# A change to a kernel

A Trainium2 kernel in raw Bass. Each change is traced through the code before it is run; then its result is given, and at the end why.

## The inputs

From the reference program:

~~~python
kernel_name = 'mk_early_fusion_d1_tok_img768_r4_259458'
~~~

The reference program's inputs, by name, type and shape:

~~~text
x: float32 [8, 3, 224, 224]
txt: float32 [8, 128, 192]
L0_tok_w: float32 [192, 768]
L0_tok_b: float32 [192]
L0_tok_cls_token: float32 [1, 1, 192]
L0_tok_pos_embedding: float32 [1, 730, 192]
L0_attn_W1: float32 [192, 384]
L0_attn_b1: float32 [384]
L0_attn_W2: float32 [192, 384]
L0_attn_b2: float32 [384]
L0_attn_conv_w: float32 [384, 1, 4]
L0_attn_conv_b: float32 [384]
L0_attn_Wf: float32 [384, 192]
L0_attn_bf: float32 [192]
L0_attn_A: float32 [384, 16]
L0_attn_WB: float32 [384, 16]
L0_attn_bB: float32 [16]
L0_attn_WC: float32 [384, 16]
L0_attn_bC: float32 [16]
L0_attn_WD: float32 [384, 384]
L0_attn_bD: float32 [384]
L0_attn_Dvec: float32 [384]
L0_ffn_phi: float32 [192, 64, 1]
L0_ffn_scale: float32 [1]
L0_ffn_w1: float32 [64, 192, 768]
L0_ffn_b1: float32 [64, 768]
L0_ffn_w2: float32 [64, 768, 192]
L0_ffn_b2: float32 [64, 192]
~~~

## The kernel

This version passes the check below. Parts that the changes do not touch are left out, as marked.

~~~python
from contextlib import ExitStack
import concourse.bass as bass
from concourse import mybir
F32 = mybir.dt.float32
F32R = mybir.dt.float32r
ALU = mybir.AluOpType
ACT = mybir.ActivationFunctionType
AX = mybir.AxisListType
B = 8
P = 128
D = 192
HALF = D // 2
HID = 384
CT = HID // P
TAPS = 4
GRID = 27
NPATCH = GRID * GRID
NIMG = NPATCH + 1
NTXT = 128
SEQ = NIMG + NTXT
BLOCKS = (GRID + 1) * GRID
CH = 3
TILES = 7
TOK = TILES * P
LASTP = NPATCH - 5 * P
CLS = 5 * P + LASTP
TXT0 = 6 * P
SPLIT = 430
LSPLIT = TOK // 2
EXP = 64
FF = 768
KJ = FF // P
GROUP = 8
NG = EXP // GROUP
PAIRS = GROUP // 2
# ... lines 36 to 42 stand in the diff
SEG = ((0, NIMG), (TXT0, TOK))
def now(x):
    return x() if callable(x) else x
def build(nc, xp, txt, wt, tb, cls, pos, w1, w2, chan, wf, bf, phi, scale, ew1, eb1, ew2, eb2, out):
    with ExitStack() as ctx:
        def sb(name, shape, dt=F32):
            return ctx.enter_context(nc.sbuf_tensor(name, shape, dt))
        def sem(name):
            return ctx.enter_context(nc.semaphore(name))
        H = sb("H", [P, B, TILES, D])
# ... lines 53 to 55 left out
        ident = sb("ident", [P, P])
# ... lines 57 to 59 left out
        stage_lo = nc.alloc_sbuf_tensor_at("stage_lo", [P, EARLY, UNIT], F32, offset=stage_lo_at)
        base = stage_lo_at + EARLY * UNIT * 4
        end = now(nc.sbuf_usable_end)
        def arena():
            at = [base]
            def take(name, shape, dt=F32):
                size = 4
                for n in shape[1:]:
                    size *= n
                t = nc.alloc_sbuf_tensor_at(name, shape, dt, offset=at[0])
# ... lines 70 to 104 stand in the diff
        sd1 = one("sd1", [P, TILES])
        rs1 = one("rs1", [P, TILES])
# ... lines 107 to 131 left out
        SEL = two("SEL", [P, 96])
        YS = two("YS", [P, PAIRS, 2 * D])
        YB = two("YB", [P, B, D])
        low_lo = nc.alloc_sbuf_tensor_at("low_lo", [P, EARLY, UNIT], F32R, offset=stage_lo_at)
        low_hi = nc.alloc_sbuf_tensor_at("low_hi", [P, SLOTS - EARLY, UNIT], F32R, offset=base)
        def stage(s):
            return stage_lo[:, s, :] if s < EARLY else stage_hi[:, s - EARLY, :]
        def low(s):
            return low_lo[:, s, :] if s < EARLY else low_hi[:, s - EARLY, :]
        PS = ctx.enter_context(nc.psum_tensor("PS", [P, 8, 512], F32))
        def bank(i):
            return PS[:, i, :]
        def slot(first, t):
            return PS[:, first + t // 2 % 2, (t % 2) * 256:(t % 2) * 256 + D]
# ... lines 146 to 160 stand in the diff
        xb_done = [sem("xb_done0"), sem("xb_done1")]
        xb_used = [sem("xb_used0"), sem("xb_used1")]
        le_ready, max_ready, exp_done, pad_done, rec_done, d_ready = (sem(n) for n in ("le_ready", "max_ready", "exp_done", "pad_done", "rec_done", "d_ready"))
# ... lines 164 to 180 stand in the diff
        def hold(eng, held):
            eng.sem_inc(held, 1)
        def load_w1(sp, s, e0):
            dst = stage(s).rearrange("p (k h) -> p k h", k=3)
            sp.dma_start(dst[:, 0:2, :], ew1[bass.ds(e0, 2), 0:P, :].rearrange("e d h -> d e h")).then_inc(staged[s], 16)
            sp.dma_start(dst[0:64, 2, :], ew1[bass.ds(e0, 1), P:D, :].rearrange("e d h -> (e d) h")).then_inc(staged[s], 16)
            sp.dma_start(dst[64:P, 2, :], ew1[bass.ds(e0 + 1, 1), P:D, :].rearrange("e d h -> (e d) h")).then_inc(staged[s], 16)
        def load_w2(sp, s, e0):
            dst = stage(s).rearrange("p (c e n) -> p c e n", c=3, e=2)
# ... lines 190 to 195 stand in the diff
                n_const = [0]
                def const(dst, src):
                    sp.dma_start(dst, src).then_inc(in_const, 16)
                    n_const[0] += 1
                def load_x(b):
# ... lines 201 to 208 stand in the diff
                sp.dma_start(TBb[:, :], tb.unsqueeze(0).broadcast_to([P, D])).then_inc(in_pos, 16)
                sp.dma_start(CB[0:LASTP, :], tb.unsqueeze(0).broadcast_to([LASTP, D])).then_inc(in_pos, 16)
                sp.dma_start(CB[LASTP:LASTP + 1, :], cls).then_inc(in_pos, 16)
                const(H[:, :, 6, :], txt.rearrange("b p d -> p b d"))
                const(W12[:, :, 0:HID], w1.rearrange("(s q) h -> q s h", s=2))
                const(W12[:, :, HID:2 * HID], w2.rearrange("(s q) h -> q s h", s=2))
                const(CHAN[:, :, :], chan)
                const(Wf[:, :, :], wf.rearrange("(c p) d -> p c d", p=P))
                const(BF[:, :], bf.unsqueeze(0).broadcast_to([P, D]))
                const(PHI[:, :, :], phi.rearrange("(s q) n o -> q s (n o)", s=2))
                const(SC[:, :], scale.unsqueeze(0).broadcast_to([HALF, 1]))
                const(b1T[:, :, :], eb1)
                const(b2e[:, :], eb2)
# ... lines 222 to 232 stand in the diff
                nc.gpsimd.memset(ident[:, :], 0.0).then_inc(id_ready, 1)
                nc.gpsimd.memset(A[:, :, 0:TAPS - 1], 0.0).then_inc(a_pad, 1)
                nc.gpsimd.memset(AG[:, :, CLS + 1:TXT0], 0.0).then_inc(a_pad, 1)
                pool.wait_ge(id_ready, 1)
                nc.gpsimd.affine_select(out=ident[:, :], in_=ident[:, :], compare_op=ALU.not_equal, fill=1.0,
                                        base=0, pattern=[[-1, P]], channel_multiplier=1).then_inc(id_ready, 1)
                nc.gpsimd.memset(ones[:, :], 1.0).then_inc(id_ready, 1)
                pool.wait_ge(in_const, N_CONST)
                def add_bf(b):
                    pool.wait_ge(norm1, b * TILES + TILES)
# ... lines 243 to 268 left out
            def _(pe):
                def embed(b):
                    pe.wait_ge(in_x, b * 16 + 16)
                    for t in range(6):
                        m = P if t < 5 else LASTP
                        if t % 2 == 0:
                            wait(pe, emb_used, b * 3 + t // 4)
                        for c in range(CH):
                            for r in range(2):
                                at = r * GRID + t * P
                                mm = nc.tensor.matmul(slot(E_BANK, t)[0:m], X[:, c, at:at + m], Wt[:, c, r, :],
# ... lines 280 to 295 stand in the diff
                        c, half = i // 2, i % 2
# ... lines 297 to 304 stand in the diff
                    for t in range(TILES):
                        if t % 2 == 0:
                            wait(pe, wf_used, b * 4 + (t // 2 - 1))
                        for c in range(CT):
                            mm = nc.tensor.matmul(slot(F_BANK, t), AG[:, c, t * P:(t + 1) * P], Wf[:, c, :],
                                                  start=(c == 0), stop=(c == CT - 1))
# ... lines 311 to 348 stand in the diff
                def inputs_turn(s):
                    pe.wait_ge(xs_ready, s * 2)
                    pe.wait_ge(xb_used[0], uses_inputs(s))
                    hold(pe, held_pe)
# ... lines 353 to 368 stand in the diff
                        norm2_rows(b)
                    mixer_in(b, 2, 4)
                    if before:
                        logits(b)
                    mixer_in(b, 4, 6)
# ... lines 374 to 388 stand in the diff
                with pe.Fori(1, B - 1) as b:
                    step(b, True, True)
# ... lines 391 to 394 left out
                softmax_turns(B)
                inputs(B)
                inputs_turn(B)
            @block.scalar
            def _(act):
# ... lines 400 to 419 stand in the diff
                        wait(act, conv_done, b * CT)
                    for i in range(first, last):
                        c, half = i // 2, i % 2
                        lo, hi = (0, SPLIT) if half == 0 else (SPLIT, SEQ)
                        act.wait_ge(w_done, b * 12 + (i + 1))
                        nc.scalar.activation(A[:, c, TAPS - 1 + lo:TAPS - 1 + hi], bank(W_BANK + i % 2)[:, 0:hi - lo], ACT.Identity,
                                             bias=CHAN[:, c, TAPS + 1:TAPS + 2]).then_inc(a_ready, 1)
                        act.wait_ge(a_ready, b * 6 + (i + 1))
                        act.sem_inc(w_used, 1)
# ... lines 429 to 432 left out
                def keep_g(b):
                    for c in range(CT):
                        bias = CHAN[:, c, TAPS + 2:TAPS + 3]
                        act.wait_ge(w_done, b * 12 + (6 + 2 * c + 1))
                        src = bank(W_BANK)
                        nc.scalar.activation(AG[:, c, CLS:CLS + 1], src[:, 0:1], ACT.Silu, bias=bias)
                        nc.scalar.activation(AG[:, c, 0:SPLIT - 1], src[:, 1:SPLIT], ACT.Silu, bias=bias).then_inc(w_used, 1)
                        act.wait_ge(w_done, b * 12 + (6 + 2 * c + 2))
                        src = bank(W_BANK + 1)
                        nc.scalar.activation(AG[:, c, SPLIT - 1:NPATCH], src[:, 0:NIMG - SPLIT], ACT.Silu, bias=bias)
                        nc.scalar.activation(AG[:, c, TXT0:TOK], src[:, NIMG - SPLIT:SEQ - SPLIT], ACT.Silu, bias=bias).then_inc(w_used, 1)
                        act.wait_ge(w_used, b * 12 + (6 + 2 * c + 2))
                        act.sem_inc(g_ready, 1)
                def silu_conv(b):
                    for c in range(CT):
                        act.wait_ge(conv_done, b * CT + (c + 1))
# ... lines 449 to 459 stand in the diff
                    act.sem_inc(xb_used[0], 1)
                def root2_(b):
                    act.wait_ge(var2, b * 2 + 2)
# ... lines 463 to 478 stand in the diff
                def dispatch_exp(s):
                    act.wait_ge(max_ready, s * 4)
                    for i, (lo, hi) in enumerate(SEG):
# ... lines 482 to 490 stand in the diff
                    if before:
                        keep_x2t(b)
                    keep_a(b, 2, 4)
# ... lines 494 to 508 stand in the diff
                    if after:
                        keep_xnt(b + 1)
# ... lines 511 to 521 left out
            def _(dve):
                def row(b, t):
# ... lines 524 to 530 stand in the diff
                    for q in range(3):
                        wait(dve, emb_used, b * 3 + q)
                        dve.wait_ge(emb_done, b * 3 + (q + 1))
                        if q < 2:
                            nc.vector.tensor_tensor(rows(b, q), both(E_BANK, q), PB[:, 2 * q:2 * q + 2, :], ALU.add).then_inc(emb_used, 1)
                        else:
# ... lines 537 to 542 stand in the diff
                    dve.wait_ge(stats1, b * TILES + TILES)
                    hold(dve, held_dve)
                    for t in range(TILES):
                        nc.vector.bn_aggr(mv1[:, t, :], st1[:, t, :]).then_inc(mean1, 1)
                    dve.wait_ge(mean1, b * TILES + TILES)
# ... lines 548 to 556 stand in the diff
                        wait(dve, ag_ready, b * 9 + (3 * c - 6))
                        cv = CV[:, c, :]
                        nc.vector.tensor_scalar(cv, A[:, c, 0:SEQ], CHAN[:, c, 0:1], None, ALU.mult).then_inc(tap_done, 1)
                        for k in range(1, TAPS):
# ... lines 561 to 567 stand in the diff
                            nc.vector.bn_stats(st2[:, t, :], row(b, t)).then_inc(stats2, 1)
                    for q in range(4):
                        wait(dve, wf_used, b * 4 + q)
                        dve.wait_ge(wf_done, b * 4 + (q + 1))
                        if q < 3:
                            nc.vector.tensor_tensor(rows(b, q), both(F_BANK, q), rows(b, q), ALU.add).then_inc(wf_used, 1)
                        else:
                            nc.vector.tensor_tensor(row(b, 6), slot(F_BANK, 6), row(b, 6), ALU.add).then_inc(wf_used, 1)
                        if q > 0:
                            stats(2 * q - 2, 2 * q - 1)
                    dve.wait_ge(wf_used, b * 4 + 4)
                    hold(dve, held_dve)
                    stats(6)
                    dve.wait_ge(stats2, b * TILES + TILES)
                    hold(dve, held_dve)
                    for t in range(TILES):
                        nc.vector.bn_aggr(mv2[:, t, :], st2[:, t, :]).then_inc(mean2, 1)
# ... lines 585 to 590 stand in the diff
                    nc.vector.tensor_tensor(nr2[:, :], sd2[:, 1, :], rs2[:, :], ALU.mult).then_inc(len2, 1)
                    dve.wait_ge(len2, b * 5 + 2)
                    nc.vector.tensor_scalar(nq2[:, :], nr2[:, :], EPS_L2, None, ALU.max).then_inc(len2, 1)
                    dve.wait_ge(len2, b * 5 + 3)
                    nc.vector.reciprocal(ri2[:, :], nq2[:, :]).then_inc(len2, 1)
# ... lines 596 to 602 stand in the diff
                def dispatch_max(s):
                    dve.wait_ge(le_ready, s * 2)
                    for i, (lo, hi) in enumerate(SEG):
                        nc.vector.reduce_max(mx2[EXP:P, i:i + 1], LE[EXP:P, lo:hi], AX.X).then_inc(max_ready, 1)
# ... lines 607 to 609 left out
                    nc.vector.tensor_scalar(nmx[EXP:P, :], mxa[EXP:P, :], -1.0, None, ALU.mult).then_inc(max_ready, 1)
                def dispatch_scale(s):
# ... lines 612 to 615 left out
                    dve.wait_ge(rec_done, s * 2)
# ... lines 617 to 623 stand in the diff
                    nc.vector.tensor_tensor(CS[:, :, :], src, rmx[:, :].unsqueeze(2).broadcast_to([P, TILES, EXP]), ALU.subtract).then_inc(cs_ready, 1)
                    dve.wait_ge(cs_ready, s * 1)
                    dve.sem_inc(xb_used[0], 1)
                def combine_sum(s):
                    dve.wait_ge(ce_ready, s * 1)
                    nc.vector.reduce_sum(rsm[:, :], CE[:, :, 0:EXP], AX.X).then_inc(rsum_done, 1)
# ... lines 630 to 636 stand in the diff
                def keep_xt(s):
                    dve.wait_ge(xb_done[0], uses_inputs(s) + 1)
                    nc.vector.tensor_copy(XT[:, :, bass.ds(s - 1, 1), :].rearrange("p h o n -> p h (o n)"),
                                          bank(X_BANK)[:, 0:2 * EXP].rearrange("p (h n) -> p h n", h=2)).then_inc(xb_used[0], 1)
                dve.wait_ge(in_pos, 6 * 16)
                nc.vector.tensor_tensor(PB[:, 0:5, :], PB[:, 0:5, :], TBb[:, :].unsqueeze(1).broadcast_to([P, 5, D]), ALU.add).then_inc(pos_ready, 1)
# ... lines 643 to 648 stand in the diff
                nc.vector.reciprocal(pn[:, :], pr[:, :]).then_inc(phi_rec, 1)
                dve.wait_ge(phi_rec, 1)
                nc.vector.tensor_scalar(pr[:, :], pn[:, :], SC[:, 0:1], None, ALU.mult).then_inc(phi_sc, 1)
                dve.wait_ge(phi_sc, 1)
# ... lines 653 to 674 stand in the diff
                with dve.Fori(1, B - 1) as b:
# ... lines 676 to 683 left out
        hi_done, lo_done, w_spent = sem("hi_done"), sem("lo_done"), sem("w_spent")
# ... lines 685 to 701 left out
        with nc.Block() as block:
            @block.sync
            def _(sp):
                def load(g, p, second):
                    k = unit_w2(g, p) if second else unit_w1(g, p)
                    wait(sp, w_spent, k * 3 - 21)
                    if second:
# ... lines 709 to 717 stand in the diff
                    for p in range(PAIRS):
                        load(g, p, False)
                        load(g, p, True)
                for p in range(PAIRS):
                    load(NG, p, True)
            @block.gpsimd
            def _(pool):
# ... lines 725 to 732 left out
                def send(g):
                    for p in range(PAIRS):
                        pool.wait_ge(ys_ready, g * PAIRS + (p + 1))
                        for k in range(2):
                            e = 2 * p + k
                            for r in range(2):
                                n = g * GROUP + e + EXP * r
                                dst = YB[n:n + 1, :, :]
# ... lines 741 to 746 left out
            def _(pe):
                def first(g, p):
# ... lines 749 to 752 left out
                    for c in range(3):
# ... lines 754 to 756 left out
                        for n in range(2):
                            cols = slice(n * HID, (n + 1) * HID)
                            for i, w in enumerate((WH[:, ring, cols], low(s)[:, c * CHUNK + n * HID:c * CHUNK + (n + 1) * HID])):
                                mm = nc.tensor.matmul(bank(H_BANK + n)[:, 0:HID], x, w,
                                                      start=(p == 0 and c == 0 and i == 0), stop=(p == PAIRS - 1 and c == 2 and i == 1))
                        mm.then_inc(w_spent, 1)
                def turn(g):
# ... lines 764 to 766 left out
                    for j in range(KJ):
                        at = (j % 3) * 96
                        mm = nc.tensor.matmul(bank(T_BANK + j // 3)[:, at:at + 96], hs[:, :, j], SEL[:, :], start=True, stop=True)
                        if j % 3 == 2:
                            mm.then_inc(t_done, 1)
                def second(g, p):
# ... lines 773 to 777 left out
                    for c in range(3):
                        pe.wait_ge(lo_done, k * 3 + (c + 1))
                        ring = (3 * s + c) % HIS
                        for j in range(2):
                            x = HH[:, 2 * c + j, :, :, :].rearrange("p e r b -> p (e r b)")
                            for i, w in enumerate((WH[:, ring, :], low(s)[:, c * CHUNK:(c + 1) * CHUNK])):
                                w = w.rearrange("p (e j d) -> p e j d", e=2, j=2)[:, :, j, :]
                                mm = nc.tensor.matmul(bank(Y_BANK + p % 2)[:, 0:2 * D], x, w,
# ... lines 786 to 841 left out
            def _(dve):
                def diagonal(g):
# ... lines 844 to 846 left out
                    for part in range(2):
                        for n, (r, s, k, at) in enumerate(((slice(0, P), 0, 0, 0), (slice(0, P), 0, 1, P + 16), (slice(0, 64), 1, 0, 2 * P), (slice(64, P), 1, 1, 2 * P + 16))):
                            src = x[r, s, :, :].rearrange("p b (q k) -> p q b k", k=2)[:, :, :, k]
# ... lines 850 to 959 left out
~~~

## The check

Each version is built for the chip and then run in the instruction-level simulator with its race detector on. The run must end, and the outputs must be finite and agree with the reference within bounds. A version can fail by a data race, a semaphore race, a deadlock, NaN or inf, wrong values, a read of memory that it has not written, or a refusal by the build. The simulator fills memory that was never written with NaN and refuses most reads of bytes that still belong to an earlier tile.

## Change 1, to the kernel above

~~~diff
--- before.py
+++ after.py
@@ -36,7 +36,10 @@
 UNIT = 3 * FF
 CHUNK = UNIT // 3
 SLOTS = 8
-EARLY = 3
+EARLY = 1
+SLOT_AFTER_EMBED = 2
+SLOT_AFTER_MIXER = 4
+SLOT_AFTER_CONV = 5
 HIS = 6
 EPS_LN = 1e-5
 EPS_L2 = 1e-12
@@ -70,35 +73,45 @@
                 at[0] += (size + 31) // 32 * 32
                 assert at[0] <= end, (name, at[0], end)
                 return t
+            take.at = at
             return take
         one = arena()
         X = one("X", [P, CH, BLOCKS])
         Wt = one("Wt", [P, CH, 2, D])
         PB = one("PB", [P, 6, D])
+        PHI = one("PHI", [HALF, 2, EXP])
+        assert one.at[0] >= base + SLOT_AFTER_EMBED * UNIT * 4
+        XNH = one("XNH", [HALF, 2, SEQ], F32R)
+        XNL = one("XNL", [HALF, 2, SEQ], F32R)
+        WLa = one.at[0]
         W12 = one("W12", [HALF, 2, 2 * HID])
+        W12L = nc.alloc_sbuf_tensor_at("W12L", [HALF, 2, 2 * HID], F32R, offset=WLa)
+        W12H = one("W12H", [HALF, 2, 2 * HID], F32R)
+        assert one.at[0] >= base + SLOT_AFTER_MIXER * UNIT * 4
+        A = one("A", [P, CT, TAPS - 1 + SEQ])
+        assert one.at[0] >= base + SLOT_AFTER_CONV * UNIT * 4
+        CV = one("CV", [P, CT, SEQ])
+        assert one.at[0] >= base + (SLOTS - EARLY) * UNIT * 4
         CHAN = one("CHAN", [P, CT, TAPS + 3])
         Wf = one("Wf", [P, CT, D])
         BF = one("BF", [P, D])
-        PHI = one("PHI", [HALF, 2, EXP])
         PHN = one("PHN", [HALF, 2, 2 * EXP])
         SC = one("SC", [HALF, 1])
         pn = one("pn", [HALF, EXP])
         pr = one("pr", [HALF, EXP])
         XN = one("XN", [P, TILES, D])
         XN2 = one("XN2", [P, TILES, D])
-        XNT = one("XNT", [HALF, 2, SEQ])
+        X2T = one("X2T", [HALF, 2, TOK])
         CB, TBb = XN[:, 0, :], XN[:, 1, :]
-        ones = XNT[:, 0, 0:HALF]
-        X2T = one("X2T", [HALF, 2, TOK])
+        ones = CV[0:HALF, 0, 0:HALF]
         PSQ = X2T[:, :, 0:EXP]
-        A = one("A", [P, CT, TAPS - 1 + SEQ])
-        CV = one("CV", [P, CT, SEQ])
         AG = one("AG", [P, CT, TOK])
         LE = one("LE", [P, TOK])
         DT = one("DT", [P, TILES, EXP])
         CS = one("CS", [P, TILES, EXP])
         CE = one("CE", [P, TILES, 2 * EXP])
         XS = one("XS", [EXP, 4 * EXP])
+        nm1 = one("nm1", [P, TILES])
         st1 = one("st1", [P, TILES, 6])
         mv1 = one("mv1", [P, TILES, 2])
         ve1 = one("ve1", [P, TILES])
@@ -146,15 +159,17 @@
         def both(first, q):
             return PS[:, first + q % 2, :].rearrange("p (t n) -> p t n", t=2)[:, :, 0:D]
         W_BANK, E_BANK, F_BANK, X_BANK = 0, 2, 4, 6
+        TURN1 = (E_BANK, E_BANK + 1, X_BANK, X_BANK + 1)
+        TURN2 = (F_BANK, F_BANK + 1, X_BANK, X_BANK + 1)
         H_BANK, T_BANK, Y_BANK, O_BANK = 0, 2, 4, 6
         in_const, in_pos, in_cls = sem("in_const"), sem("in_pos"), sem("in_cls")
-        in_x = sem("in_x")
+        in_x, in_wt, w12_hi, w12_lo = sem("in_x"), sem("in_wt"), sem("w12_hi"), sem("w12_lo")
         pos_ready, cls_ready, zeroed, id_ready, a_pad = (sem(n) for n in ("pos_ready", "cls_ready", "zeroed", "id_ready", "a_pad"))
         phi_sq, phi_sum, phi_root, phi_clip, phi_rec, phi_sc, phi_ready = (sem("phi" + n) for n in "abcdefg")
         emb_done, emb_used = sem("emb_done"), sem("emb_used")
         stats1, mean1, var1, root1, rstd1, norm1 = (sem(n) for n in ("stats1", "mean1", "var1", "root1", "rstd1", "norm1"))
         stats2, mean2, var2, root2, len2, norm2 = (sem(n) for n in ("stats2", "mean2", "var2", "root2", "len2", "norm2"))
-        xnt_ready, x2t_ready = sem("xnt_ready"), sem("x2t_ready")
+        turned, xnt_high, xnt_ready, x2t_ready = sem("turned"), sem("xnt_high"), sem("xnt_ready"), sem("x2t_ready")
         w_done, w_used, a_ready, g_ready = sem("w_done"), sem("w_used"), sem("a_ready"), sem("g_ready")
         tap_done, conv_done, silu_done, ag_ready = sem("tap_done"), sem("conv_done"), sem("silu_done"), sem("ag_ready")
         bf_added, wf_done, wf_used = sem("bf_added"), sem("wf_done"), sem("wf_used")
@@ -164,17 +179,21 @@
         rmax_done, dt_ready, cs_ready, ce_ready, rsum_done, xs_ready = (sem(n) for n in ("rmax_done", "dt_ready", "cs_ready", "ce_ready", "rsum_done", "xs_ready"))
         staged = [sem(f"staged{s}") for s in range(SLOTS)]
         held_pe, held_dve, held_pool = sem("held_pe"), sem("held_dve"), sem("held_pool")
-        PER_STEP = (9, 7)
+        PER_STEP = (7, 5)
         def uses(s, j):
             if isinstance(s, int) and s == B:
-                return 4 + PER_STEP[j] * (B - 1) - 2
-            return s * PER_STEP[j] + (4 - PER_STEP[j])
+                return 2 + PER_STEP[j] * (B - 1) - 1
+            return s * PER_STEP[j] + (2 - PER_STEP[j])
         def uses_norm1(b, j):
             if isinstance(b, int) and b < 2:
-                return 2 * b
-            return uses(b - 1, j) + (6 - j)
+                return b
+            return uses(b - 1, j) + (5 if j == 0 else 4)
+        def turns(b, norm):
+            if norm == 1:
+                return 2 * b if isinstance(b, int) and b < 2 else b * 4 - 2
+            return b * 4 + (4 if not isinstance(b, int) or b < B - 1 else 2)
         def uses_inputs(s):
-            return uses(s, 0) + (8 if not isinstance(s, int) or s < B - 1 else 6)
+            return uses(s, 0) + (6 if not isinstance(s, int) or s < B - 1 else 5)
         def wait(eng, s, n):
             if not isinstance(n, int) or n > 0:
                 eng.wait_ge(s, n)
@@ -190,6 +209,17 @@
             src = ew2[bass.ds(e0, 2), :, :].rearrange("e (p c j) d -> p c e (j d)", c=3, j=2)
             for c in range(3):
                 sp.dma_start(dst[:, c, :, :], src[:, c, :, :]).then_inc(staged[s], 16)
+        def turned_columns(q):
+            if q < 2:
+                return ((slice(1 + q * 256, 257 + q * 256), slice(0, 256)),)
+            if q == 2:
+                return ((slice(513, NIMG), slice(0, P + LASTP)), (slice(0, 1), slice(P + LASTP, P + LASTP + 1)))
+            return ((slice(NIMG, SEQ), slice(0, P)),)
+        def load_unit(sp, k):
+            if k < PAIRS or k % 2 == 0:
+                load_w1(sp, k, 2 * k if k < PAIRS else GROUP + k - PAIRS)
+            else:
+                load_w2(sp, k, k - PAIRS - 1)
         with nc.Block() as block:
             @block.sync
             def _(sp):
@@ -201,8 +231,8 @@
                     if not (isinstance(b, int) and b == 0):
                         sp.wait_ge(emb_done, b * 3)
                     sp.dma_start(X[:, :, :], xp[bass.ds(b, 1), :, :, :].rearrange("o p c n -> (o p) c n")).then_inc(in_x, 16)
+                sp.dma_start(Wt[:, :, :, :], wt).then_inc(in_wt, 16)
                 load_x(0)
-                const(Wt[:, :, :, :], wt)
                 sp.dma_start(PB[:, 0:5, :], pos[1:1 + 5 * P, :].rearrange("(t p) d -> p t d", p=P)).then_inc(in_pos, 16)
                 sp.dma_start(PB[0:LASTP, 5, :], pos[1 + 5 * P:NIMG, :]).then_inc(in_pos, 16)
                 sp.dma_start(PB[LASTP:LASTP + 1, 5, :], pos[0:1, :]).then_inc(in_pos, 16)
@@ -222,11 +252,23 @@
                 sp.wait_ge(pos_ready, 2)
                 sp.wait_ge(zeroed, 1)
                 sp.dma_start(H[LASTP:LASTP + 1, :, 5, :], PB[LASTP:LASTP + 1, 5, :].unsqueeze(1).broadcast_to([1, B, D])).then_inc(in_cls, 16)
-                for p in range(EARLY):
-                    load_w1(sp, p, 2 * p)
+                for k in range(EARLY):
+                    load_unit(sp, k)
                 with sp.Fori(1, B) as b:
                     load_x(b)
-            N_CONST = 11 * 16
+                sp.wait_ge(emb_used, B * 3)
+                for k in range(EARLY, EARLY + SLOT_AFTER_EMBED):
+                    load_unit(sp, k)
+                sp.wait_ge(w_done, B * 12)
+                for k in range(EARLY + SLOT_AFTER_EMBED, EARLY + SLOT_AFTER_MIXER):
+                    load_unit(sp, k)
+                sp.wait_ge(conv_done, B * CT)
+                for k in range(EARLY + SLOT_AFTER_MIXER, EARLY + SLOT_AFTER_CONV):
+                    load_unit(sp, k)
+                sp.wait_ge(ag_ready, B * CT * 3)
+                for k in range(EARLY + SLOT_AFTER_CONV, SLOTS):
+                    load_unit(sp, k)
+            N_CONST = 10 * 16
             @block.gpsimd
             def _(pool):
                 nc.gpsimd.memset(H[:, :, 5, :], 0.0).then_inc(zeroed, 1)
@@ -280,16 +322,16 @@
                                                       start=(c + r == 0), stop=(c == CH - 1 and r == 1))
                         if t % 2:
                             mm.then_inc(emb_done, 1)
-                def transposes(src, normed, count, n0):
+                def transposes(src, normed, count, banks, n0):
                     for q in range(4):
-                        j = q % 2
-                        wait(pe, xb_used[j], n0[j] + q // 2)
+                        if q >= 2:
+                            wait(pe, xb_used[q - 2], n0[q - 2])
                         for t in range(2 * q, min(2 * q + 2, TILES)):
                             pe.wait_ge(normed, count + t + 1)
                             for s in range(2):
                                 at = s * 256 + (t % 2) * P
-                                mm = nc.tensor.transpose(bank(X_BANK + j)[0:HALF, at:at + P], src[:, t, s * HALF:(s + 1) * HALF], ident[:, :])
-                        mm.then_inc(xb_done[j], 1)
+                                mm = nc.tensor.transpose(bank(banks[q])[0:HALF, at:at + P], src[:, t, s * HALF:(s + 1) * HALF], ident[:, :])
+                        mm.then_inc(turned if q < 2 else xb_done[q - 2], 1)
                 def mixer_in(b, first, last):
                     pe.wait_ge(xnt_ready, b * 5 + 5)
                     for i in range(first, last):
@@ -297,8 +339,9 @@
                         lo, hi = (0, SPLIT) if half == 0 else (SPLIT, SEQ)
                         wait(pe, w_used, b * 12 + (i - 1))
                         for s in range(2):
-                            mm = nc.tensor.matmul(bank(W_BANK + i % 2)[:, 0:hi - lo], W12[:, s, c * P:(c + 1) * P], XNT[:, s, lo:hi],
-                                                  start=(s == 0), stop=(s == 1))
+                            for k, (w, x) in enumerate(((W12H, XNH), (W12H, XNL), (W12L, XNH))):
+                                mm = nc.tensor.matmul(bank(W_BANK + i % 2)[:, 0:hi - lo], w[:, s, c * P:(c + 1) * P], x[:, s, lo:hi],
+                                                      start=(s + k == 0), stop=(s == 1 and k == 2))
                         mm.then_inc(w_done, 1)
                 def mixer_out(b):
                     pe.wait_ge(ag_ready, b * 9 + 9)
@@ -311,38 +354,38 @@
                         if t % 2 or t == TILES - 1:
                             mm.then_inc(wf_done, 1)
                 def norm2_rows(s):
-                    transposes(XN2, norm2, s * TILES - TILES, (uses(s, 0), uses(s, 1)))
+                    transposes(XN2, norm2, s * TILES - TILES, TURN2, (uses(s, 0), uses(s, 1)))
                 def logits(s):
                     pe.wait_ge(x2t_ready, s * 4)
                     for j in range(2):
-                        pe.wait_ge(xb_used[j], uses(s, j) + 2)
+                        pe.wait_ge(xb_used[j], uses(s, j) + 1)
                         for h in range(2):
                             mm = nc.tensor.matmul(bank(X_BANK + j)[:, 0:LSPLIT], PHN[:, h, :], X2T[:, h, j * LSPLIT:(j + 1) * LSPLIT],
                                                   start=(h == 0), stop=(h == 1))
                         mm.then_inc(xb_done[j], 1)
                 def logit_rows(s):
                     pe.wait_ge(le_ready, s * 2)
-                    pe.wait_ge(xb_used[0], uses(s, 0) + 3)
+                    pe.wait_ge(xb_used[0], uses(s, 0) + 2)
                     hold(pe, held_pe)
                     for t in range(TILES):
                         mm = nc.tensor.transpose(bank(X_BANK)[:, t * EXP:(t + 1) * EXP], LE[0:EXP, t * P:(t + 1) * P], ident[0:EXP, 0:EXP])
                     mm.then_inc(xb_done[0], 1)
                 def softmax_turns(s):
                     pe.wait_ge(d_ready, s * 1)
-                    pe.wait_ge(xb_used[1], uses(s, 1) + 3)
+                    pe.wait_ge(xb_used[1], uses(s, 1) + 2)
                     hold(pe, held_pe)
                     for t in range(TILES):
                         mm = nc.tensor.transpose(bank(X_BANK + 1)[:, t * EXP:(t + 1) * EXP], LE[EXP:P, t * P:(t + 1) * P], ident[EXP:P, EXP:P])
                     mm.then_inc(xb_done[1], 1)
                     pe.wait_ge(ce_ready, s * 1)
                     for j, tiles in ((0, range(0, 4)), (1, range(4, TILES))):
-                        pe.wait_ge(xb_used[j], uses(s, j) + 4)
+                        pe.wait_ge(xb_used[j], uses(s, j) + 3)
                         for t in tiles:
                             mm = nc.tensor.transpose(bank(X_BANK + j)[:, (t % 4) * P:(t % 4 + 1) * P], CE[:, t, :], ident[:, :])
                         mm.then_inc(xb_done[j], 1)
                 def inputs(s):
                     pe.wait_ge(dt_ready, s * 1)
-                    pe.wait_ge(xb_used[0], uses(s, 0) + 5)
+                    pe.wait_ge(xb_used[0], uses(s, 0) + 4)
                     for t in range(TILES):
                         mm = nc.tensor.matmul(bank(X_BANK)[0:EXP, 0:D], DT[:, t, :], XN2[:, t, :], start=(t == 0), stop=(t == TILES - 1))
                     mm.then_inc(xb_done[0], 1)
@@ -353,16 +396,18 @@
                     for h in range(2):
                         mm = nc.tensor.transpose(bank(X_BANK)[:, h * EXP:(h + 1) * EXP], XS[:, h * P:(h + 1) * P], ident[0:EXP, 0:EXP])
                     mm.then_inc(xb_done[0], 1)
+                pe.wait_ge(in_wt, 16)
+                embed(0)
                 pe.wait_ge(in_const, N_CONST)
                 pe.wait_ge(id_ready, 3)
                 pe.wait_ge(phi_sq, 1)
                 for s in range(2):
                     mm = nc.tensor.matmul(bank(W_BANK)[0:HALF, 0:EXP], ones[:, :], PSQ[:, s, :], start=(s == 0), stop=(s == 1))
                 mm.then_inc(phi_sum, 1)
-                embed(0)
-                transposes(XN, norm1, 0, (0, 0))
+                transposes(XN, norm1, 0, TURN1, (0, 0))
                 pe.wait_ge(phi_root, 1)
                 pe.wait_ge(phi_ready, 2)
+                pe.wait_ge(w12_lo, 1)
                 def step(b, before, after):
                     mixer_in(b, 0, 2)
                     if before:
@@ -374,15 +419,15 @@
                     if before:
                         logit_rows(b)
                     mixer_in(b, 6, 12)
-                    if before:
-                        softmax_turns(b)
                     if after:
                         embed(b + 1)
+                    if before:
+                        softmax_turns(b)
                     mixer_out(b)
                     if before:
                         inputs(b)
                     if after:
-                        transposes(XN, norm1, b * TILES + TILES, (uses_norm1(b + 1, 0), uses_norm1(b + 1, 1)))
+                        transposes(XN, norm1, b * TILES + TILES, TURN1, (uses_norm1(b + 1, 0), uses_norm1(b + 1, 1)))
                     if before:
                         inputs_turn(b)
                 step(0, False, True)
@@ -400,20 +445,20 @@
                 def root1_(b):
                     act.wait_ge(var1, b + 1)
                     nc.scalar.activation(sd1[:, :], ve1[:, :], ACT.Sqrt).then_inc(root1, 1)
+                def norm1_(b):
+                    act.wait_ge(rstd1, b * 2 + 2)
+                    for t in range(TILES):
+                        nc.scalar.activation(XN[:, t, :], H[:, bass.ds(b, 1), t, :].rearrange("p o d -> p (o d)"), ACT.Identity,
+                                             bias=nm1[:, t:t + 1], scale=rs1[:, t:t + 1]).then_inc(norm1, 1)
                 def keep_xnt(b):
                     for q in range(4):
-                        j = q % 2
-                        act.wait_ge(xb_done[j], uses_norm1(b, j) + (q // 2 + 1))
-                        src = bank(X_BANK + j)[0:HALF, :].rearrange("p (s n) -> p s n", s=2)
                         if q < 2:
-                            nc.scalar.activation(XNT[:, :, 1 + q * 256:1 + (q + 1) * 256], src, ACT.Identity).then_inc(xnt_ready, 1)
-                        elif q == 2:
-                            nc.scalar.activation(XNT[:, :, 513:NIMG], src[:, :, 0:P + LASTP], ACT.Identity).then_inc(xnt_ready, 1)
-                            nc.scalar.activation(XNT[:, :, 0:1], src[:, :, P + LASTP:P + LASTP + 1], ACT.Identity).then_inc(xnt_ready, 1)
+                            act.wait_ge(turned, turns(b, 1) + (q + 1))
                         else:
-                            nc.scalar.activation(XNT[:, :, NIMG:SEQ], src[:, :, 0:P], ACT.Identity).then_inc(xnt_ready, 1)
-                        act.wait_ge(xnt_ready, b * 5 + (q + 1 if q < 2 else q + 2))
-                        act.sem_inc(xb_used[j], 1)
+                            act.wait_ge(xb_done[q - 2], uses_norm1(b, q - 2) + 1)
+                        for dst, src in turned_columns(q):
+                            nc.scalar.activation(XNH[:, :, dst], bank(TURN1[q])[0:HALF, :].rearrange("p (s n) -> p s n", s=2)[:, :, src],
+                                                 ACT.Identity).then_inc(xnt_high, 1)
                 def keep_a(b, first, last):
                     if first == 0:
                         act.wait_ge(a_pad, 2)
@@ -449,11 +494,11 @@
                         nc.scalar.activation(CV[:, c, :], CV[:, c, :], ACT.Silu, bias=CHAN[:, c, TAPS:TAPS + 1]).then_inc(silu_done, 1)
                 def keep_combine(s):
                     for j, lo, hi in ((0, 0, 4 * P), (1, 4 * P, TOK)):
-                        act.wait_ge(xb_done[j], uses(s, j) + 5)
+                        act.wait_ge(xb_done[j], uses(s, j) + 4)
                         nc.scalar.activation(CTt[:, bass.ds(s - 1, 1), lo:hi].rearrange("p o n -> p (o n)"), bank(X_BANK + j)[:, 0:hi - lo],
                                              ACT.Identity).then_inc(xb_used[j], 1)
                 def keep_inputs(s):
-                    act.wait_ge(xb_done[0], uses(s, 0) + 6)
+                    act.wait_ge(xb_done[0], uses(s, 0) + 5)
                     nc.scalar.activation(XS[:, 0:D], bank(X_BANK)[0:EXP, 0:D], ACT.Identity).then_inc(xs_ready, 1)
                     nc.scalar.activation(XS[:, D:4 * EXP], bank(X_BANK)[0:EXP, P:D], ACT.Identity).then_inc(xs_ready, 1)
                     act.wait_ge(xs_ready, s * 2)
@@ -463,16 +508,19 @@
                     nc.scalar.activation(sd2[:, :, :], ve2[:, :, :], ACT.Sqrt).then_inc(root2, 1)
                 def keep_x2t(s):
                     for q in range(4):
-                        j = q % 2
                         cols = 256 if q < 3 else P
-                        act.wait_ge(xb_done[j], uses(s, j) + (q // 2 + 1))
-                        src = bank(X_BANK + j)[0:HALF, :].rearrange("p (s n) -> p s n", s=2)[:, :, 0:cols]
+                        if q < 2:
+                            act.wait_ge(turned, turns(s - 1, 2) + (q + 1))
+                        else:
+                            act.wait_ge(xb_done[q - 2], uses(s, q - 2) + 1)
+                        src = bank(TURN2[q])[0:HALF, :].rearrange("p (s n) -> p s n", s=2)[:, :, 0:cols]
                         nc.scalar.activation(X2T[:, :, q * 256:q * 256 + cols], src, ACT.Identity).then_inc(x2t_ready, 1)
-                        act.wait_ge(x2t_ready, s * 4 + (q - 3))
-                        act.sem_inc(xb_used[j], 1)
+                        if q >= 2:
+                            act.wait_ge(x2t_ready, s * 4 + (q - 3))
+                            act.sem_inc(xb_used[q - 2], 1)
                 def keep_logits(s):
                     for j in range(2):
-                        act.wait_ge(xb_done[j], uses(s, j) + 3)
+                        act.wait_ge(xb_done[j], uses(s, j) + 2)
                         nc.scalar.activation(LE[:, j * LSPLIT:(j + 1) * LSPLIT], bank(X_BANK + j)[:, 0:LSPLIT], ACT.Identity).then_inc(le_ready, 1)
                         act.wait_ge(le_ready, s * 2 + (j - 1))
                         act.sem_inc(xb_used[j], 1)
@@ -482,9 +530,11 @@
                         nc.scalar.activation(LE[EXP:P, lo:hi], LE[EXP:P, lo:hi], ACT.Exp, bias=nmx[EXP:P, :],
                                              accum_out=es[EXP:P, i:i + 1]).then_inc(exp_done, 1)
                 act.wait_ge(in_const, N_CONST)
+                nc.scalar.activation(W12H[:, :, :], W12[:, :, :], ACT.Identity).then_inc(w12_hi, 1)
                 act.wait_ge(phi_sum, 1)
                 nc.scalar.activation(pn[:, :], bank(W_BANK)[0:HALF, 0:EXP], ACT.Sqrt).then_inc(phi_root, 1)
                 root1_(0)
+                norm1_(0)
                 keep_xnt(0)
                 def step(b, before, after):
                     keep_a(b, 0, 2)
@@ -494,15 +544,17 @@
                     if before:
                         keep_logits(b)
                     keep_a(b, 4, 6)
+                    keep_g(b)
+                    silu_conv(b)
                     if before:
                         dispatch_exp(b)
                         combine_exp(b)
-                    keep_g(b)
-                    silu_conv(b)
+                    if after:
+                        root1_(b + 1)
                     if before:
                         keep_combine(b)
                     if after:
-                        root1_(b + 1)
+                        norm1_(b + 1)
                     root2_(b)
                     if before:
                         keep_inputs(b)
@@ -524,7 +576,7 @@
                     return H[:, bass.ds(b, 1), t, :].rearrange("p o d -> p (o d)")
                 def rows(b, q):
                     return H[:, bass.ds(b, 1), 2 * q:2 * q + 2, :].rearrange("p o t d -> p (o t) d")
-                def norm_in(b):
+                def norm_in(b, middle):
                     def stats(*tiles):
                         for t in tiles:
                             nc.vector.bn_stats(st1[:, t, :], row(b, t)).then_inc(stats1, 1)
@@ -537,6 +589,8 @@
                             nc.vector.tensor_tensor(row(b, 4), slot(E_BANK, 4), PB[:, 4, :], ALU.add)
                             nc.vector.tensor_tensor(row(b, 5)[0:LASTP], slot(E_BANK, 5)[0:LASTP], PB[0:LASTP, 5, :], ALU.add).then_inc(emb_used, 1)
                         stats(*((6,), (0, 1), (2, 3))[q])
+                        if q == 1 and middle:
+                            middle()
                     dve.wait_ge(emb_used, b * 3 + 3)
                     hold(dve, held_dve)
                     stats(4, 5)
@@ -548,9 +602,19 @@
                     nc.vector.tensor_scalar(ve1[:, :], mv1[:, :, 1], EPS_LN, None, ALU.add).then_inc(var1, 1)
                     dve.wait_ge(root1, b + 1)
                     nc.vector.reciprocal(rs1[:, :], sd1[:, :]).then_inc(rstd1, 1)
-                    dve.wait_ge(rstd1, b + 1)
-                    for t in range(TILES):
-                        nc.vector.tensor_scalar(XN[:, t, :], row(b, t), mv1[:, t, 0:1], rs1[:, t:t + 1], ALU.subtract, ALU.mult).then_inc(norm1, 1)
+                    dve.wait_ge(rstd1, b * 2 + 1)
+                    nc.vector.scalar_tensor_tensor(out=nm1[:, :], in0=mv1[:, :, 0], scalar=-1.0, in1=rs1[:, :], op0=ALU.mult, op1=ALU.mult).then_inc(rstd1, 1)
+                def keep_xnt(b):
+                    done = 0
+                    for q in range(4):
+                        done += len(turned_columns(q))
+                        dve.wait_ge(xnt_high, b * 5 + done)
+                        for dst, src in turned_columns(q):
+                            nc.vector.tensor_tensor(XNL[:, :, dst], bank(TURN1[q])[0:HALF, :].rearrange("p (s n) -> p s n", s=2)[:, :, src],
+                                                    XNH[:, :, dst].bitcast(F32), ALU.subtract).then_inc(xnt_ready, 1)
+                        if q >= 2:
+                            dve.wait_ge(xnt_ready, b * 5 + done)
+                            dve.sem_inc(xb_used[q - 2], 1)
                 def conv(b, channels):
                     for c in channels:
                         dve.wait_ge(a_ready, b * 6 + (2 * c + 2))
@@ -561,7 +625,7 @@
                             dve.wait_ge(tap_done, b * 9 + (3 * c + k))
                             mm = nc.vector.scalar_tensor_tensor(out=cv, in0=A[:, c, k:k + SEQ], scalar=CHAN[:, c, k:k + 1], in1=cv, op0=ALU.mult, op1=ALU.add)
                             mm.then_inc(tap_done if k < TAPS - 1 else conv_done, 1)
-                def norm_mid(b, before):
+                def norm_mid(b, before, after):
                     dve.wait_ge(bf_added, b + 1)
                     def stats(*tiles):
                         for t in tiles:
@@ -585,6 +649,8 @@
                     dve.wait_ge(mean2, b * TILES + TILES)
                     nc.vector.tensor_scalar(ve2[:, 0, :], mv2[:, :, 1], EPS_LN, None, ALU.add).then_inc(var2, 1)
                     nc.vector.tensor_scalar(ve2[:, 1, :], mv2[:, :, 1], float(D), None, ALU.mult).then_inc(var2, 1)
+                    if after:
+                        keep_xnt(b + 1)
                     dve.wait_ge(root2, b + 1)
                     nc.vector.reciprocal(rs2[:, :], sd2[:, 0, :]).then_inc(len2, 1)
                     dve.wait_ge(len2, b * 5 + 1)
@@ -596,7 +662,7 @@
                     dve.wait_ge(len2, b * 5 + 4)
                     nc.vector.tensor_tensor(sc2[:, :], rs2[:, :], ri2[:, :], ALU.mult).then_inc(len2, 1)
                     if before:
-                        dve.wait_ge(xb_done[0], uses(b, 0) + 6)
+                        dve.wait_ge(xb_done[0], uses(b, 0) + 5)
                     dve.wait_ge(len2, b * 5 + 5)
                     for t in range(TILES):
                         nc.vector.tensor_scalar(XN2[:, t, :], row(b, t), mv2[:, t, 0:1], sc2[:, t:t + 1], ALU.subtract, ALU.mult).then_inc(norm2, 1)
@@ -617,7 +683,7 @@
                     dve.wait_ge(pad_done, s * 1)
                     nc.vector.tensor_scalar(LE[EXP:P, :], LE[EXP:P, :], erec[EXP:P, :], None, ALU.mult).then_inc(d_ready, 1)
                 def combine_max(s):
-                    dve.wait_ge(xb_done[0], uses(s, 0) + 4)
+                    dve.wait_ge(xb_done[0], uses(s, 0) + 3)
                     src = bank(X_BANK)[:, 0:TILES * EXP].rearrange("p (t n) -> p t n", n=EXP)
                     nc.vector.reduce_max(rmx[:, :], src, AX.X).then_inc(rmax_done, 1)
                     dve.wait_ge(rmax_done, s * 1)
@@ -630,7 +696,7 @@
                     dve.wait_ge(rsum_done, s * 2 - 1)
                     nc.vector.reciprocal(RC[:, bass.ds(s - 1, 1), :].rearrange("p o t -> p (o t)"), rsm[:, :]).then_inc(rsum_done, 1)
                 def keep_dispatch(s):
-                    dve.wait_ge(xb_done[1], uses(s, 1) + 4)
+                    dve.wait_ge(xb_done[1], uses(s, 1) + 3)
                     nc.vector.tensor_copy(DT[:, :, :], bank(X_BANK + 1)[:, 0:TILES * EXP].rearrange("p (t n) -> p t n", n=EXP)).then_inc(dt_ready, 1)
                     dve.wait_ge(dt_ready, s * 1)
                     dve.sem_inc(xb_used[1], 1)
@@ -643,6 +709,9 @@
                 nc.vector.tensor_tensor(PB[0:LASTP + 1, 5, :], PB[0:LASTP + 1, 5, :], CB[0:LASTP + 1, :], ALU.add).then_inc(pos_ready, 1)
                 dve.wait_ge(in_const, N_CONST)
                 nc.vector.tensor_tensor(PSQ[:, :, :], PHI[:, :, :], PHI[:, :, :], ALU.mult).then_inc(phi_sq, 1)
+                dve.wait_ge(pos_ready, 2)
+                dve.wait_ge(in_cls, 16)
+                norm_in(0, None)
                 dve.wait_ge(phi_root, 1)
                 nc.vector.tensor_scalar(pr[:, :], pn[:, :], EPS_L2, None, ALU.max).then_inc(phi_clip, 1)
                 dve.wait_ge(phi_clip, 1)
@@ -653,22 +722,25 @@
                 for s in range(2):
                     nc.vector.tensor_tensor(PHN[:, s, :].rearrange("p (r n) -> p r n", r=2), PHI[:, s, :].unsqueeze(1).broadcast_to([HALF, 2, EXP]),
                                             pr[:, :].unsqueeze(1).broadcast_to([HALF, 2, EXP]), ALU.mult).then_inc(phi_ready, 1)
-                dve.wait_ge(pos_ready, 2)
-                dve.wait_ge(in_cls, 16)
-                norm_in(0)
+                dve.wait_ge(w12_hi, 1)
+                nc.vector.tensor_tensor(W12L[:, :, :], W12[:, :, :], W12H[:, :, :].bitcast(F32), ALU.subtract).then_inc(w12_lo, 1)
+                keep_xnt(0)
                 def step(b, before, after):
                     conv(b, (0, 1))
                     if before:
                         dispatch_max(b)
                         combine_max(b)
                     conv(b, (2,))
-                    if before:
+                    def scales():
                         dispatch_scale(b)
                         combine_sum(b)
+                    if after:
+                        norm_in(b + 1, scales if before else None)
+                    elif before:
+                        scales()
+                    if before:
                         keep_dispatch(b)
-                    if after:
-                        norm_in(b + 1)
-                    norm_mid(b, before)
+                    norm_mid(b, before, after)
                     if before:
                         keep_xt(b)
                 step(0, False, True)
@@ -709,9 +781,7 @@
                         load_w2(sp, slot_w2(g, p), g * GROUP + (2 * p - GROUP))
                     else:
                         load_w1(sp, slot_w1(g, p), g * GROUP + 2 * p)
-                for p in range(EARLY, PAIRS):
-                    load(0, p, False)
-                for p in range(PAIRS):
+                for p in range(PAIRS // 2, PAIRS):
                     load(1, p, False)
                     load(1, p, True)
                 with sp.Fori(2, NG) as g:
~~~

### Trace

1. The hunks in diff order.
 - Constants: `EARLY` goes 3→1; three slot thresholds are added.
 - Arena: X, Wt, PB, PHI, XNH, XNL, W12 (W12L on the same bytes), W12H, A, CV come first; `ones` moves into CV; `nm1` is new.
 - Banks `TURN1` and `TURN2`; semaphores `in_wt`, `w12_hi`, `w12_lo`, `turned`, `xnt_high`.
 - Counts: `PER_STEP` (7, 5), `uses*`, `turns`.
 - Loading: `load_unit` fills slots inside the first block; `N_CONST` is 10*16; the second block starts at `PAIRS // 2`.
 - PE: transposes use four banks; `mixer_in` runs three F32R products; `embed` moves earlier.
 - ACT: `norm1_` is new; `keep_xnt` writes XNH; exp work moves after silu.
 - DVE: `nm1`, `keep_xnt` writing XNL, W12L, `scales` in mid-`norm_in`.

2. Space. XNT (6880 padded) becomes XNH and XNL, W12H adds 6144, nm1 adds 32: +13056 bytes. The base falls by 2*9216 = 18432, so arena one ends 5376 bytes lower. In arena two, stage_hi's declaration is not printed, but `low_hi` is sized `SLOTS - EARLY` from `base`, so a matching stage_hi ends where it did.

3. Asserts, offsets from base. X 9088, Wt 13696, PB 18304, PHI 18816 ≥ 18432. XNH 25696, XNL 32576, W12 38720, W12H 44864 ≥ 36864. A (10336) 55200 ≥ 46080. CV (10304) 65504 ≥ 64512. All four hold.

4. Do early slot loads overwrite live data?
 - Slots 1-2, [0, 18432), wait `emb_used` 24: X, Wt, PB and 128 bytes of PHI. PB's last reads are the adds that raise it; X and Wt reads precede through `emb_done`. PHI's reads precede `phi_ready`, which PE awaits before step 0. The PB→H DMA is covered by DVE's `in_cls` wait.
 - Slots 3-4, up to 36864, wait `w_done` 96: PHI's tail, XNH, XNL, part of W12. PE is their last reader, and MATMULs complete in order as the Trainium skill's TensorE page says; DVE's reads of XNH precede `xnt_ready`.
 - Slot 5, up to 46080, holds W12's tail, W12H and A's first 1216 bytes. `conv_done` 24 comes from the last tap of channel 2, step 7.
 - Slots 6-7 hold A and CV; `ag_ready` 72 is the last gate multiply, nine per step.
 No live byte is hit.

5. Is the right expert loaded? k=0..3: `load_w1` of 0, 2, 4, 6. k=4: W1 of 8; k=5: W2 of 0; k=6: W1 of 10; k=7: W2 of 2. The second block's formulas give W1 `g*8+2p` = 8, 10 and W2 `g*8+(2p-8)` = 0, 2 for g=1, p=0, 1, and it resumes at p=2. Each unit posts three DMAs on its `staged`. `unit_w1` and `slot_w1` are not printed; `k*3 - 21` suits eight slots in rotation.

6. Constants. Ten `const` calls remain, matching 160. `in_pos` still counts six. Wt has `in_wt`, awaited before `embed(0)`.

7. `turned`. XN(0) and XN(1) give 4. Each step 1..6 adds norm2 2, then XN 2. `turns(b,1)`: 0, 2, then b=2: 6. `turns(s-1,2)`: s=1: 4; s=7: 28; s=8: 28+2=30, since step 7 has no XN. The counted values are the same.

8. X banks. Step uses on bank 6: norm2 q2, logits, logit_rows, combine, inputs, XN q2, inputs_turn = 7. Bank 7: norm2 q3, logits, dispatch, combine, XN q3 = 5. Base at step 1 is 2, as `s*PER+(2-PER)` gives. Waits +1, +2, +3, +4 for PE on bank 6 and consumers +1…+5 match; XN waits +5 and +4; inputs_turn +6; step 7 and s=B use +5. At s=B, 2+7*7-1 = 50 accounts for the missing XN.

9. Could banks 2-5 collide, since q<2 has no `xb_used` wait? For TURN1, PE waits `norm1`, which ACT raises after `rstd1`, after every `emb_used`. The next embed into banks 2-3 follows `mixer_in`, whose `pe.wait_ge(xnt_ready, b * 5 + 5)` covers DVE and, through `xnt_high`, ACT. For TURN2, `norm2` follows all `wf_used`; `mixer_out(b)` follows `pe.wait_ge(x2t_ready, s * 4)` in logits.

10. ACT against DVE on one bank: DVE waits `xnt_high` at 1, 2, 4, 5 per batch, so both ACT reads of q=2 are done before DVE reads that bank; ACT has moved to another bank.

11. XN, XNH, nm1 reuse. ACT rewrites XN for b+1 after its own waits on `turned` and `xb_done` for b. XNH for b+1 follows `turned`, issued after mixer_in(b) in PE order. DVE rewrites rs1 and nm1 only after `root1`, behind ACT's norm1_(b). XNL follows `xnt_high`. Pool's BF add still waits `norm1` at 7 per batch, now after ACT's reads of H.

12. W12L in place: ACT reads W12, `w12_hi`; DVE writes each element over the one it reads, `w12_lo`; PE waits it before step 0. `ones` in CV is read by PE before `phi_sum`; conv writes CV only after `a_ready`, far later.

13. Legality. The DVE subtraction has one PSUM and one SBUF input, both from partition 0. Matmul widths 430 and 428 fit a bank. F32R operands are written as F32R by ACT and DVE, a form `low_hi` also has. `start` is only s=0, k=0; `stop` is s=1, k=2. Dropping low×low loses only a second-order term.

14. Deadlock in the prologue? PE embeds, needing `emb_used` 1 from DVE's norm_in(0); DVE gets there after `phi_sq`. DVE then waits `root1`; ACT reaches root1_ after `phi_sum`, which PE raises after embed. PE transposes wait norm1_(0), which needs `rstd1` 2, raised before DVE's phi chain. DVE then finishes phi, W12L, keep_xnt. No cycle.

15. Deadlock in a middle step? conv needs only keep_a; silu needs conv(2), which DVE reaches after combine_max; logit_rows is before PE's `mixer_in(b, 6, 12)`. DVE q0, q1 need embed; `scales` needs exp, which ACT issues after silu; PE supplies q2 before softmax_turns. root1_ follows, then keep_dispatch, combine, keep_combine, mixer_out, inputs. XN q2 needs keep_inputs, behind root2_, which needs var2, raised before DVE blocks in keep_xnt. inputs_turn needs DVE's `xb_used`. It ends. Pool's softmax lines are not printed; ACT's silu and exp wait on no gate multiply of the same step, so either order there can progress.

16. Value: nm1 = -mean*rs1, so H*rs1+nm1 equals the old normalisation. `rstd1` is counted 2b+1, 2b+2.

17. No fault was found. The riskiest new access is the weight DMA into arena one while block one runs; the waits on `emb_used`, `w_done`, `conv_done` and `ag_ready` at their final counts close it. What remains is the unprinted pool and slot helper code. The forecast is a pass.

Verdict before the run: it passes the check (chance of passing: 86 in 100).

### Result

The version passed the check.

## Why change 1 passed

A near version failed with a data race:

~~~text
PsumBankConflict: PSUM bank conflict (core 0): DVE READ(PS) and the earlier Activation READ(PS) both use PSUM bank 6, partitions 0-31, and nothing orders them: the earlier instruction is Activation instruction #14 and engine DVE is only synchronized with Activation instructions through #13.
Prior Instruction I-1165 : ACT Activation out=[dt.float32r@XNH_54_set:[[1716, 96], [858, 2]]] in=[dt.float32@PS_set+3289:[[4096, 96], [256, 2]], 0, 1, 0] func=ActivationFunctionType.Identity  update:S[xnt_high]++1
[cut]
~~~

From that version to this one:

~~~diff
--- before.py
+++ after.py
@@ -608,7 +608,7 @@
                     done = 0
                     for q in range(4):
+                        done += len(turned_columns(q))
+                        dve.wait_ge(xnt_high, b * 5 + done)
                         for dst, src in turned_columns(q):
-                            done += 1
-                            dve.wait_ge(xnt_high, b * 5 + done)
                             nc.vector.tensor_tensor(XNL[:, :, dst], bank(TURN1[q])[0:HALF, :].rearrange("p (s n) -> p s n", s=2)[:, :, src],
                                                     XNH[:, :, dst].bitcast(F32), ALU.subtract).then_inc(xnt_ready, 1)
~~~

The place most likely to break is `q == 2` of the two `keep_xnt` functions. `turned_columns(2)` returns two column pairs, so ACT reads bank 6 (`TURN1[2]`) twice, raising `xnt_high` each time, and DVE then reads the same bank. In this version `done += len(turned_columns(q))` stands before `dve.wait_ge(xnt_high, b * 5 + done)`, so DVE waits for `b * 5 + 4`: both ACT reads are complete.

The near version counted inside the inner loop, so its first subtraction of this pair waited only for `b * 5 + 3`. ACT's second read could still be running. The message shows that read: it writes `XNH` with increment `xnt_high`, and its source offset 3289 is 6*512 + 217, the class column `P + LASTP`. In printed ACT order, the `W12H` copy, the square root into `pn`, `root1_`, seven `norm1_` instructions and three `XNH` copies make 13; the class copy is #14, and DVE was synchronized only through #13.

The rule is on the Trainium skill's PSUM page and in the message: two engines must not access one bank and quadrant at once, two reads included. The columns are disjoint, which does not help. The near version on a chip: not run.

The trace in hindsight. The forecast was right. Step 10 decided it: the waits at 1, 2, 4 and 5 put both class-tile reads before DVE's. Two sentences of the trace are too broad, without effect on the verdict. Step 4 calls PE the last reader of PHI's tail, but the printed reads of `PHI` are DVE's, and they are done before `phi_ready`. Step 15 says conv needs only keep_a, but it also waits `ag_ready` for the step before, which `mixer_out` of that step had already awaited. The recount agrees: arena one ends 13056 - 18432 = -5376 bytes, and when `s = B` begins `turned` stands at 30 and bank 6's count at 50. Steps 2 and 5 rested on `stage_hi`, `unit_w1` and `slot_w1`, which are not printed; steps 4 and 15 on Pool's gate and softmax lines; step 13 on the unseen writer of `low_hi`. The pass settles these for the simulator: space, slot reuse, the loader's continuation and the absence of a deadlock.

To carry over. When a change lets a second engine read a PSUM bank that another engine reads in several instructions, check that its first wait counts all of those reads, not just the one that supplies its own columns.
